# A change to a kernel

A Trainium2 kernel in raw Bass. Each change is traced through the code before it is run; then its result is given, and at the end why.

## The inputs

The reference program's inputs, by name, type and shape:

~~~text
x: float32 [32, 32, 128]
itok_B_0_8: int32 [32]
itok_B_0_2: int32 [32]
condB_tauraws: float32 [32]
cond_256: float32 [32, 32]
condB_bn2: float32 [32]
cond_1024: float32 [32, 128]
itok_B_0_7: int32 [32]
L0_cond_W1: float32 [10, 128, 32]
L0_cond_b1: float32 [10, 32]
L0_cond_W2: float32 [10, 32, 128]
L0_cond_b2: float32 [10, 128]
L0_cond_gamma: float32 [10, 128]
L0_cond_beta: float32 [10, 128]
L0_ffn_w_router: float32 [128, 16]
L0_ffn_w_fc: float32 [16, 128, 64]
L0_ffn_w_gate: float32 [16, 128, 64]
L0_ffn_w_proj: float32 [16, 64, 128]
L1_cond_W1: float32 [128, 32]
L1_cond_b1: float32 [32]
L1_cond_v: float32 [32]
L1_ffn_Wg: float32 [128, 8]
L1_ffn_W1: float32 [8, 128, 512]
L1_ffn_b1: float32 [8, 512]
L1_ffn_W2: float32 [8, 512, 128]
L1_ffn_b2: float32 [8, 128]
L2_cond_tau_ctx: float32 []
L2_cond_Wg: float32 [128, 256]
L2_cond_bg: float32 [128]
L2_cond_Wn1: float32 [32, 128]
L2_cond_bn1: float32 [32]
L2_cond_Wsoma: float32 [128, 128]
L2_cond_bsoma: float32 [128]
L2_cond_Wtemp: float32 [128, 128]
L2_cond_btemp: float32 [128]
L2_cond_Wout: float32 [128, 128]
L2_cond_gamma: float32 [128]
L2_cond_beta: float32 [128]
L2_ffn_U1: float32 [128, 32]
L2_ffn_V1: float32 [32, 512]
L2_ffn_b1: float32 [512]
L2_ffn_U2: float32 [512, 32]
L2_ffn_V2: float32 [32, 128]
L2_ffn_b2: float32 [128]
L3_cond_weight: float32 [8, 128, 128]
L3_cond_bias: float32 [8, 128]
L3_ffn_router_w: float32 [8, 128]
L3_ffn_gate_w: float32 [8, 128, 256]
L3_ffn_gate_b: float32 [8, 256]
L3_ffn_up_w: float32 [8, 128, 256]
L3_ffn_up_b: float32 [8, 256]
L3_ffn_down_w: float32 [8, 256, 128]
L3_ffn_down_b: float32 [8, 128]
~~~

## The kernel

This version passes the check below. Parts that the changes do not touch are left out, as marked.

~~~python
from contextlib import ExitStack
import concourse.bass as bass
from concourse import mybir
F32 = mybir.dt.float32
F32R = mybir.dt.float32r
BF16 = mybir.dt.bfloat16
I32 = mybir.dt.int32
U32 = mybir.dt.uint32
ALU = mybir.AluOpType
ACT = mybir.ActivationFunctionType
X_AXIS = mybir.AxisListType.X
P = 128
B, S, C = 32, 32, 128
N = B * S
TILES = N // P
BPT = P // S
HALF = 512
HALVES = N // HALF
LANGS, ADIM = 10, 32
LCH = (P, P, 64)
E0, H0, CAP = 16, 64, 4
SLOTS = E0 * CAP
E1, FF1 = 8, 512
FCH1 = FF1 // P
TOP1 = N * 2 // E1
RANK_PARTS = P // E1
DENSE1 = 2
SLOT_TILES = TOP1 // P
SPARSE1 = E1 - DENSE1
ROW1 = C + E1
BOUND = 128.0
ROUNDS = 8
D2 = 32
HN2 = 32
FF2, RK2 = 512, 32
FCH2 = FF2 // P
SUBJ = 8
E3, FF3 = 8, 256
FCH3 = FF3 // P
LAG_ORDER = list(range(1, 26)) + [0] + list(range(26, S))
TENSOR_LAGS = (0, 1, 4, 6, 9, 11, 14, 16, 19, 21, 23, 25)
TENSOR_STEPS = [i for i, lag in enumerate(LAG_ORDER) if lag in TENSOR_LAGS]
POOL_STEPS = [i for i in range(S) if i not in TENSOR_STEPS]
LAG_GROUP = 4
FILLERS = {"first inputs": 36, "layer 0 norm": 25, "expert choice": 70, "dispatch": 80, "softmax": 70,
           "sum over lags": 19, "layer 2 norm": 50}
NEG = -1.0e30
FAR = -(2.0 ** 100)
EPS = 1e-5
PACKS = {
# ... lines 51 to 73 left out
WIDTH = {pack: sum(w for _, w in fields) for pack, fields in PACKS.items()}
def bc(ap, axis, n):
    shape = list(ap.shape)
    shape.insert(axis, n)
    return ap.unsqueeze(axis).to_broadcast(shape)
def program(nc, dram, out):
    ctx = ExitStack()
    with ctx:
        def sb(name, shape, dt=F32):
            return ctx.enter_context(nc.sbuf_tensor(name, shape, dt))
        def sem(name):
            return ctx.enter_context(nc.semaphore(name))
        psum = ctx.enter_context(nc.psum_tensor("psum", [P, 8, HALF], F32))
# ... lines 87 to 89 left out
        rows_dram = nc.dram_tensor("token_rows", [N, ROW1], F32).ap()
        pos_dram = nc.dram_tensor("slot_of_token", [E1, N], BF16).ap()
        def field(pack, name):
            at = 0
            for f, w in PACKS[pack]:
                if f == name:
                    return packs[pack][:, at:at + w]
                at += w
            raise KeyError(name)
        ident, eye32, pidx = field("consts", "ident"), field("consts", "eye32"), field("early", "pidx")
# ... lines 100 to 106 left out
        far_h = sb("far_h", [LANGS, LANGS * ADIM], BF16)
        tri_batch_h = sb("tri_batch_h", [P, P], BF16)
        ones_batch_h = sb("ones_batch_h", [P, P], BF16)
        tri_all_h = sb("tri_all_h", [P, P], BF16)
        same_expert_h = sb("same_expert_h", [P, P], BF16)
        ones_h = sb("ones_h", [P, P], BF16)
        ones_f = sb("ones_f", [P, P])
        ids_f = sb("ids_f", [P, 3 * B])
        types_f = sb("types_f", [P, TILES])
        lang_b = sb("lang_b", [LANGS, B])
        lang_h = sb("lang_h", [LANGS, N], BF16)
        lang_f_rows = sb("lang_f_rows", [P, N])
        lang_f = lang_f_rows[0:LANGS, :]
# ... lines 120 to 130 left out
        with nc.sbuf_tensor("big", [P, 8 * N], F32) as big:
            pass
        with nc.sbuf_tensor("put_0", [P, SLOT_TILES, N], F32R) as put_0, \
                nc.sbuf_tensor("put_1", [P, SLOT_TILES, N], F32R) as put_1, \
                nc.sbuf_tensor("hid_s", [P, FCH1, TOP1], F32) as hid_s, \
                nc.sbuf_tensor("x_s", [P, 2, 2, TOP1], F32R) as x_s, \
                nc.sbuf_tensor("y_s", [P, 2, 2, SLOT_TILES, C], F32R) as y_s:
            pass
        put1 = (put_0, put_1)
        TURN_BANKS = (2, 5)
        OUT_BANKS = (6, 7)
# ... lines 142 to 148 left out
        with nc.sbuf_tensor("three", [P, 3 * N], F32) as three:
# ... lines 150 to 154 left out
        with nc.sbuf_tensor("res0", [P, TILES, C], F32) as res0:
# ... lines 156 to 161 left out
        with nc.sbuf_tensor("c0", [P, TILES, C], F32) as c0, \
                nc.sbuf_tensor("c0_ch", [P, N], F32) as c0_ch, \
                nc.sbuf_tensor("lg", [P, TILES, E0], F32) as lg:
# ... lines 165 to 183 left out
        with nc.sbuf_tensor("comb", [P, TILES, 2, E0, CAP], F32) as comb, \
                nc.sbuf_tensor("comb_t", [P, TILES, P], F32) as comb_t:
# ... lines 186 to 195 left out
        with nc.sbuf_tensor("slot_out", [P, B // 2, C], F32) as slot_out:
            pass
        pos_rows_a = sb("pos_rows_a", [P, 4, N], BF16)
        pos_rows = [pos_rows_a[:, n, :] for n in range(4)] + [pos_rows_b[:, n, :] for n in range(2)]
        pos_t = lang_h[0:E1, :]
        slot_want = sb("slot_want", [P, 8], BF16)
        slot_index = sb("slot_index", [P, SPARSE1, 8], U32)
# ... lines 203 to 234 left out
        with nc.sbuf_tensor("soft_e", [P, TILES, S], F32) as soft_e:
            pass
        sig1 = rows_out[:, :, C:ROW1]
        under_soft = sb("under_soft", [P, TILES * E1])
        gate1 = sb("gate1", [P, TILES, E1])
        chosen = sb("chosen", [P, TILES, E1])
        pos = sb("pos", [P, TILES, E1])
        soft_t = quarter[0][:, 0:N].rearrange("p (t i s) -> p t i s", t=TILES, i=BPT)
        rmax = sb("rmax", [P, TILES])
        rden = sb("rden", [P, TILES])
        pool_ch = sb("pool_ch", [P, N])
        xtok_pre = sem("xtok_pre")
        xtok_ready = sem("xtok_ready")
# ... lines 248 to 280 left out
        sig1_ready = sem("sig1_ready")
        gate1_ready = sem("gate1_ready")
        ptokt_ready = sem("ptokt_ready")
        ptok_ready = sem("ptok_ready")
        rows_stored = sem("rows_stored")
        pos_stored = sem("pos_stored")
        posrow_loaded = [sem("posrow_loaded_%d" % n) for n in range(3)]
        index_ready = sem("index_ready")
        xrows_loaded = [sem("xrows_loaded_%d" % n) for n in range(3)]
        xst_ready = sem("xst_ready")
        xshi_ready = sem("xshi_ready")
        xslo_ready = sem("xslo_ready")
        rank1_ready = sem("rank1_ready")
        pos_ready = sem("pos_ready")
        experts_t = sem("experts_t")
        experts_done = sem("experts_done")
# ... lines 297 to 309 left out
        y1_used = sem("y1_used")
# ... lines 311 to 328 left out
        def batch_half(ap, h):
            return ap[:, :].rearrange("p (s b) -> p s b", b=B)[:, :, h * B // 2:(h + 1) * B // 2]
# ... lines 331 to 391 left out
        def _(sp):
# ... lines 393 to 408 left out
            sp.wait_ge(ptok_ready, HALVES)
            sp.wait_ge(sig1_ready, 1)
            sp.dma_start(rows_dram.rearrange("(t p) c -> p t c", p=P), rows_out[:, :, :]).then_inc(rows_stored, 16)
            sp.wait_ge(experts_done, 2)
            sp.dma_start(pos_dram, pos_t[:, :]).then_inc(pos_stored, 16)
            sp.wait_ge(pos_stored, 16)
            for n in range(SPARSE1):
                sp.dma_start(pos_rows[n], pos_dram[DENSE1 + n:DENSE1 + n + 1, :].to_broadcast([P, N])
                             ).then_inc(posrow_loaded[min(n, 2)], 16)
            sp.wait_ge(loaded["ids"], 16)
            sp.wait_ge(ups_ready, 2 * SPARSE1)
            for b in range(B):
                subject = sp.value_load(ids_i[0:1, 2 * B + b:2 * B + b + 1], min_val=0, max_val=SUBJ - 1)
                sp.dma_start(subj_w[:, b, :], dram["subj_w"][bass.ds(subject, 1), :, :].rearrange("a h o -> (a h) o")
                             ).then_inc(subj_loaded, 16)
# ... lines 424 to 429 left out
        def _(pool):
            steps = [0]
            def chain(ins):
                steps[0] += 1
                ins.then_inc(pool_step, 1)
                pool.wait_ge(pool_step, steps[0])
# ... lines 436 to 438 left out
            pool.wait_ge(lang_ready, 2)
            nc.gpsimd.tensor_copy(lang_f[:, :].rearrange("l (b s) -> l b s", s=S), bc(lang_b[:, :], 2, S)
                                  ).then_inc(langf_ready, 1)
            pool.wait_ge(loaded["consts"], 16)
            pool.wait_ge(loaded["types"], 16)
            for dst, name in ((tri_batch_h, "tri_batch"), (ones_batch_h, "ones_batch"), (tri_all_h, "tri_all"),
                              (same_expert_h, "same_expert")):
                nc.gpsimd.tensor_copy(dst[:, :], field("consts", name))
            nc.gpsimd.tensor_scalar(subj_b[:, :], ids_f[0:SUBJ, 2 * B:3 * B], pidx[0:SUBJ, :], None, ALU.is_equal)
            chain(nc.gpsimd.tensor_copy(types_f[:, :], types_i[:, :]))
            chain(nc.gpsimd.tensor_scalar(type_sel[:, 0, :], types_f[:, :], 0.0, None, ALU.is_equal))
            chain(nc.gpsimd.tensor_scalar(type_sel[:, 1, :], types_f[:, :], 1.0, None, ALU.is_equal))
            chain(nc.gpsimd.tensor_tensor(type_sel[:, 2, :], type_sel[:, 0, :], type_sel[:, 1, :], ALU.add))
# ... lines 452 to 468 left out
            nc.gpsimd.tensor_scalar(decay[:, :], decay[:, :], alpha[:, 1:2], None, ALU.mult).then_inc(decay_ready, 1)
            def split(buf, at, weights):
                n = weights.shape[-1]
                chain(nc.gpsimd.tensor_copy(w_hi[:, buf, at:at + n], weights))
                return nc.gpsimd.tensor_tensor(w_lo[:, buf, at:at + n], weights,
                                               w_hi[:, buf, at:at + n].bitcast(F32), ALU.subtract)
            def split1(e):
                if e == 0:
                    pool.wait_ge(loaded["l1_w1"], 16)
                    pool.wait_ge(adapt_ready, 2)
                if 2 <= e < 2 + DENSE1:
                    pool.wait_ge(up1_ready, (e - 1) * FCH1 * HALVES)
                elif e >= 2:
                    pool.wait_ge(ups_ready, 2 * (e - 1 - DENSE1))
                split(e % 2, 0, field("l1_w1", "w1")[:, e * FF1:(e + 1) * FF1]).then_inc(w_split, 1)
            def negated_split(dst, part, mask):
                chain(nc.gpsimd.tensor_copy(dst, part))
                chain(nc.gpsimd.tensor_scalar(dst, dst.bitcast(F32), mask, None, ALU.mult))
                return nc.gpsimd.tensor_tensor(dst, dst.bitcast(F32), part, ALU.subtract)
            def lags(g):
                if g == 0:
                    pool.wait_ge(lag0_ready, 1)
                    for k in range(1, LAG_GROUP):
                        chain(nc.gpsimd.tensor_scalar(lag_f[:, k, :], lag_f[:, k - 1, :], alpha[:, 0:1], None, ALU.mult))
                else:
                    chain(nc.gpsimd.tensor_scalar(lag_f[:, :, :], lag_f[:, :, :], alpha_group[:, :], None, ALU.mult))
                negated_split(lag_w[:, g * LAG_GROUP:(g + 1) * LAG_GROUP, :], lag_f[:, :, :],
                              field("consts", "lo_w")).then_inc(lagw_ready, 1)
                pool.wait_ge(lagw_ready, g + 1)
# ... lines 498 to 501 left out
            split1(2)
            def gather_rows(n):
                pool.wait_ge(index_ready, n + 1)
                if n >= 3:
                    pool.wait_ge(xst_ready, n - 2)
                for s in range(SLOT_TILES):
                    nc.gpsimd.indirect_dma_start(
                        x_rows[:, n * SLOT_TILES + s, :], None, rows_dram,
                        bass.IndirectOffsetOnAxis(ap=slot_index[:, n, s:s + 1], axis=0)).then_inc(xrows_loaded[n % 3], 16)
            split1(3)
            pool.wait_ge(rows_stored, 16)
            gather_rows(0)
            gather_rows(1)
            for n in range(2, SPARSE1):
                gather_rows(n)
                split1(n + DENSE1)
            pool.wait_ge(loaded["l2_all"], 16)
            pool.wait_ge(ysplit_ready, SPARSE1)
            negated_split(v1_w[:, :], field("l2_all", "v1"), field("consts", "lo_w")).then_inc(lagw_ready, 1)
            for turn, i in enumerate(POOL_STEPS):
                if turn == 0:
                    continue
# ... lines 524 to 538 left out
        def _(pe):
            mm, tr = nc.tensor.matmul, nc.tensor.transpose
            def mm_split(dst, buf, at, cols):
                w = slice(at, at + P)
                mm(dst, w_hi[:, buf, w], x_hi[:, cols], start=True, stop=False)
                mm(dst, w_hi[:, buf, w], x_lo[:, cols], start=False, stop=False)
                return mm(dst, w_lo[:, buf, w], x_hi[:, cols], start=False, stop=True)
            def keep_warm(reason, bank):
                for _ in range(FILLERS[reason]):
                    mm(psum[:, bank, 0:P], ones_h[:, :], ones_h[:, :], start=True, stop=True)
# ... lines 549 to 554 left out
            for h in range(HALVES):
                cols = slice(h * HALF, (h + 1) * HALF)
                pe.wait_ge(loaded[("x_ch", "x_ch2")[h]], 16)
                for k, rows in enumerate(LCH):
                    dst = psum[0:rows, 3 * h + k, :]
                    mm(dst, w1[:, k * P:k * P + rows], x_ch[:, cols], start=True, stop=False)
                    if h == 0 and k == 0:
                        pe.wait_ge(lang_ready, 3)
                    mm(dst, far_h[:, k * P:k * P + rows], lang_h[:, cols], start=False, stop=True).then_inc(ad_ready, 1)
            pe.wait_ge(loaded["l0_small"], 16)
            pe.wait_ge(langf_ready, 1)
# ... lines 566 to 680 left out
            UNITS = FCH1 * HALVES
            def up1(u):
                e, k, h = units[u]
                if u >= 3:
                    pe.wait_ge(hid1_ready, u - 2)
                if k == 0 and h == 0:
                    pe.wait_ge(w_split, e + 1)
                mm_split(psum[:, u % 3, :], e % 2, k * P, slice(h * HALF, (h + 1) * HALF)).then_inc(up1_ready, 1)
            def down1(e, h, pair):
                bank = (3 if e == 0 else 0) + h
                if pair == 0:
                    pe.wait_ge(hid1_ready, (e + 1) * UNITS)
                for t in range(4 * h + 2 * pair, 4 * h + 2 * pair + 2):
                    for k in range(FCH1):
                        at = (e * FCH1 + k) * C
                        last = mm(psum[:, bank, (t % 4) * C:(t % 4 + 1) * C], hid[:, e, k, t * P:(t + 1) * P],
                                  field("l1_w2", "w2")[:, at:at + C], start=(k == 0), stop=(k == FCH1 - 1))
                if pair == 1:
                    last.then_inc(y1_ready, 1)
# ... lines 700 to 708 left out
            for r in range(ROUNDS):
                pe.wait_ge(enough_ready, r + 1)
                mm(psum[:, 6, 0:1], same_expert_h[:, :], enough_h[:, :], start=True, stop=True).then_inc(count_ready, 1)
                if r < 4:
                    for u in range(3 * r + 2, 3 * r + 5):
# ... lines 714 to 730 left out
            def ranks(bank, flags_h):
                mm(psum[:, bank, 0:TILES * E1], tri_all_h[:, :], flags_h[:, :], start=True, stop=False)
                for t in range(TILES - 1):
                    last = mm(psum[:, bank, (t + 1) * E1:TILES * E1].rearrange("p (a e) -> p a e", e=E1),
                              ones_h[:, :], bc(flags_h[:, t * E1:(t + 1) * E1], 1, TILES - 1 - t), start=False,
                              stop=(t == TILES - 2))
                return last
# ... lines 738 to 743 left out
            last.then_inc(rank1_ready, 1)
            down1(1, 0, 0)
            pe.wait_ge(choice_ready, 3)
            ranks(6, chosen_h).then_inc(rank1_ready, 1)
            down1(1, 0, 1)
            pe.wait_ge(pos_ready, 1)
            for t in range(TILES):
                last = tr(psum[0:E1, 5 + t // 4, (t % 4) * P:(t % 4 + 1) * P], pos[:, t, :], ident)
                if t % 4 == 3:
                    last.then_inc(experts_t, 1)
            down1(1, 1, 0)
            down1(1, 1, 1)
            pe.wait_ge(gate1_ready, 1)
            for t in range(TILES):
                if t == 4:
                    pe.wait_ge(experts_done, 1)
                last = tr(psum[0:E1, (7, 5)[t // 4], (t % 4) * P:(t % 4 + 1) * P], gate1[:, t, :], ident)
                if t % 4 == 3:
                    last.then_inc(experts_t, 1)
            def turn_slots(n):
                pe.wait_ge(xrows_loaded[n % 3], 16 * SLOT_TILES * (n // 3 + 1))
                if n >= 2:
                    pe.wait_ge(xslo_ready, n - 1)
                for s in range(SLOT_TILES):
                    last = tr(psum[:, TURN_BANKS[n % 2], s * P:(s + 1) * P], x_rows[:, n * SLOT_TILES + s, 0:C], ident)
                last.then_inc(xst_ready, 1)
            def ups1(n):
                e = DENSE1 + n
                pe.wait_ge(w_split, e + 1)
                pe.wait_ge(xshi_ready, n + 1)
                if n == 0:
                    pe.wait_ge(y1_used, 2)
                for k in range(FCH1):
                    if k % 2 == 0 and n >= 1:
                        pe.wait_ge(hids_ready, FCH1 * (n - 1) + k + 2)
                    dst = psum[:, 3 + k // 2, (k % 2) * TOP1:(k % 2 + 1) * TOP1]
                    w = slice(k * P, (k + 1) * P)
                    mm(dst, w_lo[:, e % 2, w], x_s[:, n % 2, 0, :], start=True, stop=False)
                    mm(dst, w_hi[:, e % 2, w], x_s[:, n % 2, 0, :], start=False, stop=False)
                    if k == 0:
                        pe.wait_ge(xslo_ready, n + 1)
                    last = mm(dst, w_hi[:, e % 2, w], x_s[:, n % 2, 1, :], start=False, stop=True)
                    if k % 2 == 1:
                        last.then_inc(ups_ready, 1)
            def downs1(n):
                e = DENSE1 + n
                if n >= 2:
                    pe.wait_ge(ysplit_ready, n - 1)
                pe.wait_ge(hids_ready, FCH1 * (n + 1))
                for s in range(SLOT_TILES):
                    for k in range(FCH1):
                        at = (e * FCH1 + k) * C
                        last = mm(psum[:, OUT_BANKS[n % 2], s * C:(s + 1) * C], hid_s[:, k, s * P:(s + 1) * P],
                                  field("l1_w2", "w2")[:, at:at + C], start=(k == 0), stop=(k == FCH1 - 1))
                last.then_inc(ys_ready, 1)
            def scatter1(n):
                pe.wait_ge(ysplit_ready, n + 1)
                pe.wait_ge(put_ready, n + 1)
                for h in range(HALVES):
                    for s in range(SLOT_TILES):
                        at = max(s * P, h * HALF)
                        end = min(s * P + N - P, (h + 1) * HALF)
                        for part in range(2):
                            last = mm(psum[:, h, at - h * HALF:end - h * HALF], y_s[:, n % 2, part, s, :],
                                      put1[n % 2][:, s, at:end], start=False,
                                      stop=(n == SPARSE1 - 1 and s == SLOT_TILES - 1 and part == 1))
                    if n == SPARSE1 - 1:
                        last.then_inc(x2t_ready, 1)
                    elif h == 1:
                        last.then_inc(put_used, 1)
            pe.wait_ge(loaded["l2_all"], 16)
            def others1(h):
                if h == 0:
                    pe.wait_ge(experts_done, 4)
                    pe.wait_ge(y1_used, 4)
                mm(psum[:, h, :], field("l1_small", "b2")[0:E1, :], gate1_t[:, h * HALF:(h + 1) * HALF],
                   start=True, stop=False)
                for t in range(4 * h, 4 * h + 4):
                    mm(psum[:, h, (t % 4) * P:(t % 4 + 1) * P], x_tok[:, t, :], ident, start=False, stop=False)
            others1(0)
            others1(1)
            turn_slots(0)
            turn_slots(1)
            for n in range(SPARSE1):
                ups1(n)
                if n >= 1 and n + 1 < SPARSE1:
                    turn_slots(n + 1)
                if n >= 1:
                    scatter1(n - 1)
                downs1(n)
            scatter1(SPARSE1 - 1)
            l2 = lambda name: field("l2_all", name)
            halves = [slice(h * HALF, (h + 1) * HALF) for h in range(HALVES)]
            for h, cols in enumerate(halves):
                pe.wait_ge(x2ch_ready, h + 1)
                mm(psum[0:HN2, 4 + h, :], l2("wn1"), x_ch[:, cols], start=True, stop=True).then_inc(net_pre, 1)
            for h, cols in enumerate(halves):
# ... lines 841 to 845 left out
            for h, cols in enumerate(halves):
                mm(psum[:, h, :], l2("wg_x"), x_ch[:, cols], start=True, stop=False)
                mm(psum[:, h, :], l2("wg_ctx"), ctx_ch[:, cols], start=False, stop=True).then_inc(wg_pre, 1)
            pe.wait_ge(mod_ready, 2)
            pe.wait_ge(wg_ready, 2)
            pe.wait_ge(soma_ready, 2)
            pe.wait_ge(lagw_ready, S // LAG_GROUP)
            def add_step(i):
                turn = TENSOR_STEPS.index(i)
                first, final = turn == 0, i == TENSOR_STEPS[-1]
                start = 0 if first else LAG_ORDER[i] * B
                pe.wait_ge(prod_ready, i + 1)
                for h in range(HALVES):
                    at = max(start, h * HALF)
                    if at < (h + 1) * HALF:
                        last = mm(psum[:, 6 + h, at - h * HALF:HALF], ident,
                                  prod_t[:, turn % 2, at - start:(h + 1) * HALF - start], start=first, stop=final)
                last.then_inc(added, 1)
# ... lines 864 to 948 left out
            def up3(u):
                e, k, h = units3[u]
                if k == 0 and h == 0:
                    pe.wait_ge(w_split, e + 9)
                if u == 1:
                    pe.wait_ge(lg3_used, 1)
                if u >= 2:
                    pe.wait_ge(silu3_ready, u - 1)
                mm_split(psum[:, u % 2, :], e % 2, k * P, halves[h]).then_inc(g3_ready, 1)
                if u >= 2:
                    pe.wait_ge(hid3_ready, u - 1)
                mm_split(psum[:, 2 + u % 2, :], e % 2, FF3 + k * P, halves[h]).then_inc(u3_ready, 1)
            def down3(e, h):
                pe.wait_ge(hid3_ready, (e + 1) * UNITS3 - 1 + h)
                turn = e if e <= 1 else e + 1
                if turn >= 1:
                    pe.wait_ge(y3_used, 2 * (turn - 1) + h + 1)
                for t in range(4 * h, 4 * h + 4):
                    for k in range(FCH3):
                        at = (e * FCH3 + k) * C
                        last = mm(psum[:, 4 + h, (t % 4) * C:(t % 4 + 1) * C], hid[:, 0, (e % 2) * 2 + k, t * P:(t + 1) * P],
                                  field("l3_down", "down")[:, at:at + C], start=(k == 0), stop=(k == FCH3 - 1))
                last.then_inc(y3_ready, 1)
# ... lines 972 to 994 left out
        def _(act):
# ... lines 996 to 1044 left out
            for h in range(HALVES):
                act.wait_ge(xtok_pre, h + 1)
                nc.scalar.activation(x_tok[:, 4 * h:4 * h + 4, :], psum[:, 2 + h, :].rearrange("p (t c) -> p t c", c=C),
                                     ACT.Copy).then_inc(xtok_ready, 1)
            for h, cols in enumerate(halves):
                act.wait_ge(attn_ready, h + 1)
# ... lines 1051 to 1054 left out
            act.wait_ge(pooled_ready, 1)
            nc.scalar.activation(pool_ch[:, halves[0]], psum[:, 0, :], ACT.Copy).then_inc(poolch_act, 1)
            for h, cols in enumerate(halves):
                act.wait_ge((poolch_act, poolch_dve)[h], 1)
                nc.scalar.activation(x_hi[:, cols], pool_ch[:, cols], ACT.Copy).then_inc(xhi_ready, 1)
            units = [(e, k, h) for e in range(DENSE1) for k in range(FCH1) for h in range(HALVES)]
            UNITS = FCH1 * HALVES
# ... lines 1062 to 1067 left out
                                     ).then_inc(hid1_ready, 1)
            for h in range(HALVES):
                tiles = slice(4 * h, 4 * h + 4)
                src = psum[:, (5, 7)[h], :].rearrange("p (t c) -> p t c", c=C)
                act.wait_ge(ptokt_ready, h + 1)
                nc.scalar.activation(rows_out[:, tiles, 0:C], src, ACT.Copy).then_inc(ptok_ready, 1)
            for h, cols in enumerate(halves):
                act.wait_ge(experts_t, h + 1)
                nc.scalar.activation(pos_t[0:E1, cols], psum[0:E1, 5 + h, :], ACT.Copy).then_inc(experts_done, 1)
            for h, cols in enumerate(halves):
                act.wait_ge(experts_t, h + 3)
                nc.scalar.activation(gate1_t[:, cols], psum[0:E1, (7, 5)[h], :], ACT.Copy).then_inc(experts_done, 1)
            def slots_hi(n):
                act.wait_ge(xst_ready, n + 1)
                if n >= 2:
                    act.wait_ge(ups_ready, 2 * (n - 1))
                nc.scalar.activation(x_s[:, n % 2, 0, :], psum[:, TURN_BANKS[n % 2], 0:TOP1], ACT.Copy
                                     ).then_inc(xshi_ready, 1)
            slots_hi(0)
            slots_hi(1)
            for n in range(SPARSE1):
                for k in range(FCH1):
                    act.wait_ge(ups_ready, 2 * n + k // 2 + 1)
                    if k == 0 and n >= 1:
                        act.wait_ge(ys_ready, n)
                    at = (DENSE1 + n) * FCH1 + k
                    nc.scalar.activation(hid_s[:, k, :], psum[:, 3 + k // 2, (k % 2) * TOP1:(k % 2 + 1) * TOP1],
                                         ACT.Gelu, bias=field("l1_small", "b1")[:, at:at + 1]).then_inc(hids_ready, 1)
                if n >= 1 and n + 1 < SPARSE1:
                    slots_hi(n + 1)
                act.wait_ge(ys_ready, n + 1)
                if n >= 2:
                    act.wait_ge(put_used, n - 1)
                for s in range(SLOT_TILES):
                    gate = x_rows[:, n * SLOT_TILES + s, C + DENSE1 + n:C + DENSE1 + n + 1]
                    nc.scalar.activation(y_s[:, n % 2, 0, s, :], psum[:, OUT_BANKS[n % 2], s * C:(s + 1) * C],
                                         ACT.Copy, scale=gate).then_inc(yhi_ready, 1)
            l2 = lambda name: field("l2_all", name)
            for h, cols in enumerate(halves):
                act.wait_ge(x2t_ready, h + 1)
                nc.scalar.activation(x_ch[:, cols], psum[:, h, :], ACT.Copy).then_inc(x2ch_ready, 1)
            for h, cols in enumerate(halves):
                act.wait_ge(net_pre, h + 1)
# ... lines 1111 to 1146 left out
            for h, cols in enumerate(halves):
                act.wait_ge(low_pre, h + 3)
                nc.scalar.activation(low2[:, cols], psum[:, 4 + h, :], ACT.Copy).then_inc(low2_ready, 1)
            for h in range(HALVES):
                act.wait_ge(z_ready, h + 1)
                nc.scalar.activation(z_tok[:, 4 * h:4 * h + 4, :], psum[:, h, :].rearrange("p (t c) -> p t c", c=C),
                                     ACT.Copy).then_inc(ztok_ready, 1)
            for h in range(HALVES):
                act.wait_ge(xtok_pre, h + 3)
# ... lines 1156 to 1177 left out
        def _(dve):
# ... lines 1179 to 1181 left out
            def chain(ins):
                steps[0] += 1
                ins.then_inc(dve_step, 1)
                dve.wait_ge(dve_step, steps[0])
            def layer_stats(src, tiles=range(TILES)):
                for t in tiles:
                    last = nc.vector.bn_stats(bn_s[:, t, :], src(t))
                chain(last)
                for t in tiles:
                    last = nc.vector.bn_aggr(bn_m[:, t, :], bn_s[:, t, :])
                last.then_inc(var_ready, 1)
# ... lines 1193 to 1213 left out
            def affine0(h):
                tiles = slice(4 * h, 4 * h + 4)
                dve.wait_ge(affine_ready, h + 1)
                affine = psum[:, 2 * h:2 * h + 2, :].rearrange("p b (t a c) -> p (b t) a c", a=2, c=C)
                chain(tt(res0[:, tiles, :], affine[:, :, 0, :], res0[:, tiles, :], ALU.mult))
                tt(c0[:, tiles, :], affine[:, :, 1, :], res0[:, tiles, :], ALU.add).then_inc(norm_ready, 1)
# ... lines 1220 to 1234 left out
            def first_best(src, best, onehot, iota, n):
                chain(red(best[:, :], src[:, :, 0:n], X_AXIS, ALU.max))
                chain(tt(eqm[:, :, 0:n], src[:, :, 0:n], bc(best[:, :], 2, n), ALU.is_equal))
                chain(tt(eqm[:, :, 0:n], eqm[:, :, 0:n], bc(iota, 1, TILES), ALU.mult))
                chain(red(pick[:, :], eqm[:, :, 0:n], X_AXIS, ALU.min))
                return tt(onehot[:, :, 0:n], bc(iota, 1, TILES), bc(pick[:, :], 2, n), ALU.is_equal)
# ... lines 1241 to 1329 left out
            dve.wait_ge(ltok_ready, 1)
            nc.vector.tensor_copy(ltok[:, :, :].rearrange(flat), psum[:, 6, 0:TILES * E1]).then_inc(ltok_done, 1)
            for r in range(ROUNDS):
                width = 2 * BOUND / 16.0 ** (r + 1)
# ... lines 1334 to 1349 left out
            chain(tt(tied[:, :, :], tied[:, :, :], sure[:, :, :], ALU.subtract))
            nc.vector.tensor_copy(tied_h[:, :], tied[:, :, :].rearrange(flat)).then_inc(tied_ready, 1)
            dve.wait_ge(rank1_ready, 1)
            chain(ts(room[:, :], psum[:, 7, HALF - E1:HALF], -1.0, float(TOP1), ALU.mult, ALU.add))
            chain(tt(chosen[:, :, :], psum[:, 7, 0:TILES * E1].rearrange("p (t e) -> p t e", e=E1),
                     bc(room[:, :], 1, TILES), ALU.is_le))
            chain(tt(chosen[:, :, :], chosen[:, :, :], tied[:, :, :], ALU.mult))
            chain(tt(chosen[:, :, :], chosen[:, :, :], sure[:, :, :], ALU.add))
            nc.vector.tensor_copy(chosen_h[:, :], chosen[:, :, :].rearrange(flat)).then_inc(choice_ready, 1)
            dve.wait_ge(sig1_ready, 1)
            tt(gate1[:, :, :], chosen[:, :, :], sig1, ALU.mult).then_inc(gate1_ready, 1)
            dve.wait_ge(rank1_ready, 2)
            tt(pos[:, :, :].rearrange(flat), psum[:, 6, 0:TILES * E1], chosen[:, :, :].rearrange(flat), ALU.mult
               ).then_inc(pos_ready, 1)
            dve.wait_ge(pos_ready, 1)
            dve.wait_ge(gate1_ready, 1)
            def output1(e):
                for h in range(HALVES):
                    dve.wait_ge(y1_ready, 2 * e + h + 1)
                    if e >= 1:
                        dve.wait_ge(y1_used, 2 * (e - 1) + h + 1)
                    bank = (3 if e == 0 else 0) + h
                    for t in range(4 * h, 4 * h + 4):
                        last = stt(x_tok[:, t, :], psum[:, bank, (t % 4) * C:(t % 4 + 1) * C], gate1[:, t, e:e + 1],
                                   x_tok[:, t, :], ALU.mult, ALU.add)
                    last.then_inc(y1_used, 1)
            def find_slots(n):
                dve.wait_ge(posrow_loaded[min(n, 2)], 16 if n < 2 else 16 * (SPARSE1 - 2))
                nc.vector.max_index(slot_index[:, n, :], slot_want[:, :], pos_rows[n]).then_inc(index_ready, 1)
            def make_put(n):
                if n >= 2:
                    dve.wait_ge(put_used, n - 1)
                for s in range(SLOT_TILES):
                    cols = slice(s * P, s * P + N - P)
                    last = ts(put1[n % 2][:, s, cols], pos_rows[n][:, cols], field("consts", "slot_row")[:, s:s + 1],
                              None, ALU.is_equal)
                last.then_inc(put_ready, 1)
            def slots_lo(n):
                dve.wait_ge(xshi_ready, n + 1)
                tt(x_s[:, n % 2, 1, :], psum[:, TURN_BANKS[n % 2], 0:TOP1], x_s[:, n % 2, 0, :].bitcast(F32),
                   ALU.subtract).then_inc(xslo_ready, 1)
            def gated_rest(n):
                dve.wait_ge(yhi_ready, SLOT_TILES * (n + 1))
                for s in range(SLOT_TILES):
                    gate = x_rows[:, n * SLOT_TILES + s, C + DENSE1 + n:C + DENSE1 + n + 1]
                    last = stt(y_s[:, n % 2, 1, s, :], psum[:, OUT_BANKS[n % 2], s * C:(s + 1) * C], gate,
                               y_s[:, n % 2, 0, s, :].bitcast(F32), ALU.mult, ALU.subtract)
                last.then_inc(ysplit_ready, 1)
            output1(0)
            output1(1)
            find_slots(0)
            find_slots(1)
            make_put(0)
            slots_lo(0)
            slots_lo(1)
            find_slots(2)
            find_slots(3)
            make_put(1)
            for n in range(SPARSE1):
                if n + 4 < SPARSE1:
                    find_slots(n + 4)
                if n >= 1 and n + 1 < SPARSE1:
                    slots_lo(n + 1)
                gated_rest(n)
                if n + 2 < SPARSE1:
                    make_put(n + 2)
            halves = [slice(h * HALF, (h + 1) * HALF) for h in range(HALVES)]
            dve.wait_ge(decay_ready, 1)
            dve.wait_ge(x2ch_ready, 2)
            nc.vector.tensor_tensor_scan(ctx_ch[:, :], decay[:, :], x_ch[:, :], 0.0, ALU.mult, ALU.add
# ... lines 1420 to 1492 left out
            def first3():
                dve.wait_ge(lg_ready, 2)
                nc.vector.tensor_copy(lg[:, :, 0:n], psum[:, 3, 0:TILES * n].rearrange("p (t e) -> p t e", e=n)
                                      ).then_inc(lg3_used, 1)
                dve.wait_ge(lg3_used, 1)
                chain(first_best(lg, top1, oh1, iota8, n))
            def second3():
                chain(stt(rest[:, :, 0:n], oh1[:, :, 0:n], NEG, lg[:, :, 0:n], ALU.mult, ALU.add))
                chain(first_best(rest, top2, oh2, iota8, n))
                tt(rest[:, :, 0:n], lg[:, :, 0:n], bc(top1[:, :], 2, n), ALU.subtract).then_inc(rest_ready, 1)
            def kept3():
                dve.wait_ge(exp_ready, 3)
                red(exsum[:, :], ex[:, :, 0:n], X_AXIS, ALU.add)
                chain(tt(eqm[:, :, 0:n], oh1[:, :, 0:n], oh2[:, :, 0:n], ALU.add))
                nc.vector.reciprocal(rsum[:, :], exsum[:, :])
                chain(tt(prob[:, :, 0:n], ex[:, :, 0:n], eqm[:, :, 0:n], ALU.mult))
                chain(tt(prob[:, :, 0:n], prob[:, :, 0:n], bc(rsum[:, :], 2, n), ALU.mult))
                chain(red(exsum[:, :], prob[:, :, 0:n], X_AXIS, ALU.add))
            def gates3():
                chain(ts(exsum[:, :], exsum[:, :], 1e-9, None, ALU.add))
                chain(nc.vector.reciprocal(rsum[:, :], exsum[:, :]))
                tt(gate3[:, :, :], prob[:, :, 0:n], bc(rsum[:, :], 2, n), ALU.mult).then_inc(gate3_ready, 1)
                dve.wait_ge(gate3_ready, 1)
            units3 = [(e, k, h) for e in range(E3) for k in range(FCH3) for h in range(HALVES)]
            UNITS3 = FCH3 * HALVES
            def hidden3(u):
                e, k, h = units3[u]
                dve.wait_ge(silu3_ready, u + 1)
                dve.wait_ge(u3_ready, u + 1)
                if e >= 2 and u % UNITS3 == 0:
                    dve.wait_ge(y3_ready, 2 * (e - 2) + 2 + (2 if e >= 4 else 0))
                stt(hid[:, 0, (e % 2) * 2 + k, halves[h]], psum[:, 2 + u % 2, :],
                    field("l3_small", "up_b")[:, e * FCH3 + k:e * FCH3 + k + 1], silu3[:, u % 2, :],
                    ALU.add, ALU.mult).then_inc(hid3_ready, 1)
            def bias3(h):
                dve.wait_ge(y3_ready, 4 + h + 1)
                dve.wait_ge(y3_used, 2 + h + 1)
                tt(x_tok[:, 4 * h:4 * h + 4, :], psum[:, 4 + h, :].rearrange("p (t c) -> p t c", c=C),
                   x_tok[:, 4 * h:4 * h + 4, :], ALU.add).then_inc(y3_used, 1)
            def output3(g):
                e, h = g // 2, g % 2
                turn = e if e <= 1 else e + 1
                dve.wait_ge(y3_ready, 2 * turn + h + 1)
                if turn >= 1:
                    dve.wait_ge(y3_used, 2 * (turn - 1) + h + 1)
                for t in range(4 * h, 4 * h + 4):
                    last = stt(x_tok[:, t, :], psum[:, 4 + h, (t % 4) * C:(t % 4 + 1) * C], gate3[:, t, e:e + 1],
                               x_tok[:, t, :], ALU.mult, ALU.add)
                last.then_inc(y3_used, 1)
# ... lines 1542 to 1562 left out
def layouts(inputs):
    import numpy as np
    f = {k: np.asarray(v) for k, v in inputs.items()}
    def rows(a, n=P):
        a = np.asarray(a)
        return np.concatenate([a, np.zeros((n - a.shape[0],) + a.shape[1:], a.dtype)]) if a.shape[0] < n else a
    def col(a):
        return rows(np.asarray(a).reshape(-1, 1))
    def cols(a):
        return np.asarray(a).reshape(-1, P).T
    def kmajor(a):
        return a.transpose(1, 0, 2).reshape(a.shape[1], -1)
    def chunked(a):
        return a.reshape(-1, P, a.shape[-1]).transpose(1, 0, 2).reshape(P, -1)
# ... lines 1577 to 1581 left out
    fields = {
        "early": {"far": rows(np.where(own, 0.0, FAR)), "pidx": p[:, None], "eps": np.full((P, 1), EPS)},
        "l0_w1": {"w1": kmajor(f["L0_cond_W1"]), "b1": cols(rows(f["L0_cond_b1"].reshape(-1), 3 * P))},
        "consts": {
# ... lines 1586 to 1591 left out
            "iota16": np.tile(np.arange(E0) - E0, (P, 1)), "iota8": np.tile(np.arange(E3) - E3, (P, 1)),
# ... lines 1593 to 1604 left out
        "l1_small": {
            "w1c": f["L1_cond_W1"], "b1c": col(f["L1_cond_b1"]), "v": col(f["L1_cond_v"]),
            "router": np.tile(f["L1_ffn_Wg"], (1, RANK_PARTS)), "b1": cols(f["L1_ffn_b1"]),
# ... lines 1608 to 1611 left out
        "l2_decay": {
            "blend": np.tile(f["cond_1024"].T, (1, 4)), "taus": col(np.tile(f["condB_tauraws"].reshape(-1), 4)),
            "tau_ctx": np.tile(f["L2_cond_tau_ctx"].reshape(1, 1), (P, 1)),
        },
        "l2_all": {
            "wg_x": f["L2_cond_Wg"][:, 0:C].T, "wg_ctx": f["L2_cond_Wg"][:, C:2 * C].T, "bg": col(f["L2_cond_bg"]),
            "wn1": f["L2_cond_Wn1"].T, "bn1": col(f["L2_cond_bn1"]), "wn2": rows(np.tile(f["cond_256"].T, (1, 4))),
            "bn2": col(np.tile(f["condB_bn2"].reshape(-1), 4)), "wtemp": f["L2_cond_Wtemp"].T,
            "btemp": col(f["L2_cond_btemp"]), "wsoma": f["L2_cond_Wsoma"].T, "bsoma": col(f["L2_cond_bsoma"]),
            "wout": f["L2_cond_Wout"].T, "gamma": col(f["L2_cond_gamma"]), "beta": col(f["L2_cond_beta"]),
            "u1": np.tile(f["L2_ffn_U1"], (1, 4)), "v1": np.tile(f["L2_ffn_V1"], (4, 1)), "b1": cols(f["L2_ffn_b1"]),
            "u2": chunked(f["L2_ffn_U2"]), "v2": np.tile(f["L2_ffn_V2"], (4, 1)), "b2": col(f["L2_ffn_b2"]),
# ... lines 1624 to 1635 left out
        for (name, width), part in zip(names, parts):
# ... lines 1637 to 1641 left out
    arrays["ids"] = np.ascontiguousarray(np.tile(ids[None, :], (P, 1)))
    arrays["slot_no"] = np.tile(1 + np.arange(TOP1, dtype=np.float32), (P, 1))
# ... lines 1644 to 1648 left out
def kernel(**inputs):
    import concourse.bacc as bacc
    from concourse.bass_utils import run_bass_kernel_spmd
    arrays = layouts(inputs)
    nc = bacc.Bacc("TRN2", target_bir_lowering=False, num_devices=1)
    dram = {name: nc.dram_tensor("in_" + name, a.shape, mybir.dt.from_np(a.dtype), kind="ExternalInput").ap()
            for name, a in arrays.items()}
    out = nc.dram_tensor("out", (B, S, C), F32, kind="ExternalOutput").ap()
    program(nc, dram, out)
    r = run_bass_kernel_spmd(nc, [{"in_" + name: a for name, a in arrays.items()}], core_ids=[0])
    return r.results[0]["out"]
~~~

## The check

Each version is built for the chip and then run in the instruction-level simulator with its race detector on. The run must end, and the outputs must be finite and agree with the reference within bounds. A version can fail by a data race, a semaphore race, a deadlock, NaN or inf, wrong values, a read of memory that it has not written, or a refusal by the build. The simulator fills memory that was never written with NaN and refuses most reads of bytes that still belong to an earlier tile. The race detector takes semaphore waits and drains, with what follows from them, as order. Queue order serves between TensorE's matmuls and transposes, except in the row-tile case below; on another engine it does not order a compute instruction's write after an earlier compute instruction's read, whatever the distance. It also counts as data races, when nothing orders them, two engines on one PSUM bank and 32-partition quadrant, reads included; two matmuls from different row tiles of one tiling mode into one bank and quadrant; and two Pool instructions in which different Q7 cores both read or both write the same 16 partitions, the cores being counted from each operand's start partition. A wait on an engine's compute instruction covers its earlier compute instructions. Most reads of SBUF or PSUM bytes last written under another tensor's name are refused, padding included.

## Change 1, to the kernel above

~~~diff
--- before.py
+++ after.py
@@ -28,6 +28,8 @@
 SLOT_TILES = TOP1 // P
 SPARSE1 = E1 - DENSE1
 ROW1 = C + E1
+EARLY1 = 2
+SPREAD_BANKS = ((2, 7), (5, 6))
 BOUND = 128.0
 ROUNDS = 8
 D2 = 32
@@ -110,6 +112,7 @@
         tri_all_h = sb("tri_all_h", [P, P], BF16)
         same_expert_h = sb("same_expert_h", [P, P], BF16)
         ones_h = sb("ones_h", [P, P], BF16)
+        ident_h = sb("ident_h", [P, P], BF16)
         ones_f = sb("ones_f", [P, P])
         ids_f = sb("ids_f", [P, 3 * B])
         types_f = sb("types_f", [P, TILES])
@@ -238,7 +241,8 @@
         under_soft = sb("under_soft", [P, TILES * E1])
         gate1 = sb("gate1", [P, TILES, E1])
         chosen = sb("chosen", [P, TILES, E1])
-        pos = sb("pos", [P, TILES, E1])
+        pos_h = sb("pos_h", [P, TILES, E1], BF16)
+        under_pos = sb("under_pos", [P, TILES * E1 // 2])
         soft_t = quarter[0][:, 0:N].rearrange("p (t i s) -> p t i s", t=TILES, i=BPT)
         rmax = sb("rmax", [P, TILES])
         rden = sb("rden", [P, TILES])
@@ -284,7 +288,9 @@
         ptok_ready = sem("ptok_ready")
         rows_stored = sem("rows_stored")
         pos_stored = sem("pos_stored")
-        posrow_loaded = [sem("posrow_loaded_%d" % n) for n in range(3)]
+        posrow_spread = sem("posrow_spread")
+        posrow_half = sem("posrow_half")
+        posrow_loaded = sem("posrow_loaded")
         index_ready = sem("index_ready")
         xrows_loaded = [sem("xrows_loaded_%d" % n) for n in range(3)]
         xst_ready = sem("xst_ready")
@@ -412,9 +418,9 @@
             sp.wait_ge(experts_done, 2)
             sp.dma_start(pos_dram, pos_t[:, :]).then_inc(pos_stored, 16)
             sp.wait_ge(pos_stored, 16)
-            for n in range(SPARSE1):
+            for n in range(EARLY1, SPARSE1):
                 sp.dma_start(pos_rows[n], pos_dram[DENSE1 + n:DENSE1 + n + 1, :].to_broadcast([P, N])
-                             ).then_inc(posrow_loaded[min(n, 2)], 16)
+                             ).then_inc(posrow_loaded, 16)
             sp.wait_ge(loaded["ids"], 16)
             sp.wait_ge(ups_ready, 2 * SPARSE1)
             for b in range(B):
@@ -442,7 +448,7 @@
             pool.wait_ge(loaded["consts"], 16)
             pool.wait_ge(loaded["types"], 16)
             for dst, name in ((tri_batch_h, "tri_batch"), (ones_batch_h, "ones_batch"), (tri_all_h, "tri_all"),
-                              (same_expert_h, "same_expert")):
+                              (same_expert_h, "same_expert"), (ident_h, "ident")):
                 nc.gpsimd.tensor_copy(dst[:, :], field("consts", name))
             nc.gpsimd.tensor_scalar(subj_b[:, :], ids_f[0:SUBJ, 2 * B:3 * B], pidx[0:SUBJ, :], None, ALU.is_equal)
             chain(nc.gpsimd.tensor_copy(types_f[:, :], types_i[:, :]))
@@ -510,11 +516,10 @@
                         bass.IndirectOffsetOnAxis(ap=slot_index[:, n, s:s + 1], axis=0)).then_inc(xrows_loaded[n % 3], 16)
             split1(3)
             pool.wait_ge(rows_stored, 16)
-            gather_rows(0)
-            gather_rows(1)
-            for n in range(2, SPARSE1):
+            for n in range(SPARSE1):
                 gather_rows(n)
-                split1(n + DENSE1)
+                if n >= 2:
+                    split1(n + DENSE1)
             pool.wait_ge(loaded["l2_all"], 16)
             pool.wait_ge(ysplit_ready, SPARSE1)
             negated_split(v1_w[:, :], field("l2_all", "v1"), field("consts", "lo_w")).then_inc(lagw_ready, 1)
@@ -747,16 +752,26 @@
             ranks(6, chosen_h).then_inc(rank1_ready, 1)
             down1(1, 0, 1)
             pe.wait_ge(pos_ready, 1)
+            def spread_row(n):
+                for h in (1, 0):
+                    for t in range(4 * h, 4 * h + 4):
+                        last = mm(psum[:, SPREAD_BANKS[n][h], (t % 4) * P:(t % 4 + 1) * P],
+                                  pos_h[:, t, DENSE1 + n:DENSE1 + n + 1].to_broadcast([P, P]), ident_h[:, :],
+                                  start=True, stop=True)
+                    last.then_inc(posrow_spread, 1)
+            for n in range(EARLY1):
+                spread_row(n)
+            down1(1, 1, 0)
+            pe.wait_ge(y1_used, 2)
             for t in range(TILES):
-                last = tr(psum[0:E1, 5 + t // 4, (t % 4) * P:(t % 4 + 1) * P], pos[:, t, :], ident)
+                last = mm(psum[0:E1, 3 + t // 4, (t % 4) * P:(t % 4 + 1) * P], pos_h[:, t, :], ident_h[:, :],
+                          start=True, stop=True)
                 if t % 4 == 3:
                     last.then_inc(experts_t, 1)
-            down1(1, 1, 0)
             down1(1, 1, 1)
             pe.wait_ge(gate1_ready, 1)
+            pe.wait_ge(posrow_half, 2 * EARLY1)
             for t in range(TILES):
-                if t == 4:
-                    pe.wait_ge(experts_done, 1)
                 last = tr(psum[0:E1, (7, 5)[t // 4], (t % 4) * P:(t % 4 + 1) * P], gate1[:, t, :], ident)
                 if t % 4 == 3:
                     last.then_inc(experts_t, 1)
@@ -800,13 +815,13 @@
                 pe.wait_ge(ysplit_ready, n + 1)
                 pe.wait_ge(put_ready, n + 1)
                 for h in range(HALVES):
-                    for s in range(SLOT_TILES):
+                    for s in (h, 1 - h):
                         at = max(s * P, h * HALF)
                         end = min(s * P + N - P, (h + 1) * HALF)
                         for part in range(2):
                             last = mm(psum[:, h, at - h * HALF:end - h * HALF], y_s[:, n % 2, part, s, :],
-                                      put1[n % 2][:, s, at:end], start=False,
-                                      stop=(n == SPARSE1 - 1 and s == SLOT_TILES - 1 and part == 1))
+                                      put1[n % 2][:, s, at:end], start=(n == 0 and h == 1 and s == 1 and part == 0),
+                                      stop=(n == SPARSE1 - 1 and s == 1 - h and part == 1))
                     if n == SPARSE1 - 1:
                         last.then_inc(x2t_ready, 1)
                     elif h == 1:
@@ -817,20 +832,19 @@
                     pe.wait_ge(experts_done, 4)
                     pe.wait_ge(y1_used, 4)
                 mm(psum[:, h, :], field("l1_small", "b2")[0:E1, :], gate1_t[:, h * HALF:(h + 1) * HALF],
-                   start=True, stop=False)
+                   start=(h == 0), stop=False)
                 for t in range(4 * h, 4 * h + 4):
                     mm(psum[:, h, (t % 4) * P:(t % 4 + 1) * P], x_tok[:, t, :], ident, start=False, stop=False)
+            turn_slots(0)
             others1(0)
-            others1(1)
-            turn_slots(0)
-            turn_slots(1)
             for n in range(SPARSE1):
                 ups1(n)
-                if n >= 1 and n + 1 < SPARSE1:
+                if n + 1 < SPARSE1:
                     turn_slots(n + 1)
                 if n >= 1:
                     scatter1(n - 1)
                 downs1(n)
+            others1(1)
             scatter1(SPARSE1 - 1)
             l2 = lambda name: field("l2_all", name)
             halves = [slice(h * HALF, (h + 1) * HALF) for h in range(HALVES)]
@@ -1071,9 +1085,13 @@
                 src = psum[:, (5, 7)[h], :].rearrange("p (t c) -> p t c", c=C)
                 act.wait_ge(ptokt_ready, h + 1)
                 nc.scalar.activation(rows_out[:, tiles, 0:C], src, ACT.Copy).then_inc(ptok_ready, 1)
+            for n in range(EARLY1):
+                act.wait_ge(posrow_spread, 2 * n + 2)
+                nc.scalar.activation(pos_rows[n][:, 0:HALF], psum[:, SPREAD_BANKS[n][0], :], ACT.Copy
+                                     ).then_inc(posrow_half, 1)
             for h, cols in enumerate(halves):
                 act.wait_ge(experts_t, h + 1)
-                nc.scalar.activation(pos_t[0:E1, cols], psum[0:E1, 5 + h, :], ACT.Copy).then_inc(experts_done, 1)
+                nc.scalar.activation(pos_t[0:E1, cols], psum[0:E1, 3 + h, :], ACT.Copy).then_inc(experts_done, 1)
             for h, cols in enumerate(halves):
                 act.wait_ge(experts_t, h + 3)
                 nc.scalar.activation(gate1_t[:, cols], psum[0:E1, (7, 5)[h], :], ACT.Copy).then_inc(experts_done, 1)
@@ -1084,7 +1102,6 @@
                 nc.scalar.activation(x_s[:, n % 2, 0, :], psum[:, TURN_BANKS[n % 2], 0:TOP1], ACT.Copy
                                      ).then_inc(xshi_ready, 1)
             slots_hi(0)
-            slots_hi(1)
             for n in range(SPARSE1):
                 for k in range(FCH1):
                     act.wait_ge(ups_ready, 2 * n + k // 2 + 1)
@@ -1093,7 +1110,7 @@
                     at = (DENSE1 + n) * FCH1 + k
                     nc.scalar.activation(hid_s[:, k, :], psum[:, 3 + k // 2, (k % 2) * TOP1:(k % 2 + 1) * TOP1],
                                          ACT.Gelu, bias=field("l1_small", "b1")[:, at:at + 1]).then_inc(hids_ready, 1)
-                if n >= 1 and n + 1 < SPARSE1:
+                if n + 1 < SPARSE1:
                     slots_hi(n + 1)
                 act.wait_ge(ys_ready, n + 1)
                 if n >= 2:
@@ -1359,9 +1376,13 @@
             dve.wait_ge(sig1_ready, 1)
             tt(gate1[:, :, :], chosen[:, :, :], sig1, ALU.mult).then_inc(gate1_ready, 1)
             dve.wait_ge(rank1_ready, 2)
-            tt(pos[:, :, :].rearrange(flat), psum[:, 6, 0:TILES * E1], chosen[:, :, :].rearrange(flat), ALU.mult
+            tt(pos_h[:, :, :].rearrange(flat), psum[:, 6, 0:TILES * E1], chosen[:, :, :].rearrange(flat), ALU.mult
                ).then_inc(pos_ready, 1)
-            dve.wait_ge(pos_ready, 1)
+            for n in range(EARLY1):
+                dve.wait_ge(posrow_spread, 2 * n + 2)
+                nc.vector.tensor_copy(pos_rows[n][:, HALF:N], psum[:, SPREAD_BANKS[n][1], :]).then_inc(posrow_half, 1)
+                dve.wait_ge(posrow_half, 2 * n + 2)
+                nc.vector.max_index(slot_index[:, n, :], slot_want[:, :], pos_rows[n]).then_inc(index_ready, 1)
             dve.wait_ge(gate1_ready, 1)
             def output1(e):
                 for h in range(HALVES):
@@ -1374,7 +1395,7 @@
                                    x_tok[:, t, :], ALU.mult, ALU.add)
                     last.then_inc(y1_used, 1)
             def find_slots(n):
-                dve.wait_ge(posrow_loaded[min(n, 2)], 16 if n < 2 else 16 * (SPARSE1 - 2))
+                dve.wait_ge(posrow_loaded, 16 * (SPARSE1 - EARLY1))
                 nc.vector.max_index(slot_index[:, n, :], slot_want[:, :], pos_rows[n]).then_inc(index_ready, 1)
             def make_put(n):
                 if n >= 2:
@@ -1397,19 +1418,15 @@
                 last.then_inc(ysplit_ready, 1)
             output1(0)
             output1(1)
-            find_slots(0)
-            find_slots(1)
+            slots_lo(0)
             make_put(0)
-            slots_lo(0)
-            slots_lo(1)
             find_slots(2)
-            find_slots(3)
             make_put(1)
             for n in range(SPARSE1):
-                if n + 4 < SPARSE1:
-                    find_slots(n + 4)
-                if n >= 1 and n + 1 < SPARSE1:
+                if n + 1 < SPARSE1:
                     slots_lo(n + 1)
+                if n + 3 < SPARSE1:
+                    find_slots(n + 3)
                 gated_rest(n)
                 if n + 2 < SPARSE1:
                     make_put(n + 2)
~~~

### Trace

1. The diff, hunk by hunk.
   - Constants: `EARLY1 = 2`, `SPREAD_BANKS = ((2, 7), (5, 6))`.
   - Buffers: `ident_h` is added. `pos` (F32) becomes `pos_h` (BF16) plus the pad `under_pos`.
   - Semaphores: the list `posrow_loaded[3]` becomes `posrow_spread`, `posrow_half` and a single `posrow_loaded`.
   - SP: DMA broadcasts only for rows n = 2..5.
   - Pool: fills `ident_h`; the gather loop is folded into one.
   - PE: `spread_row(0)` and `spread_row(1)` use banks 7, 2, 6, 5. Position transposes become matmuls in banks 3 and 4 after `y1_used` 2. Gate transposes wait for `posrow_half` 4 and drop the `experts_done` 1 wait.
   - PE: `scatter1` gets a new s order and a new start flag. `others1(1)` moves to the end. `turn_slots(1)` moves after `ups1(0)`.
   - ACT: copies the first halves of rows 0 and 1, reads banks 3 and 4, and calls `slots_hi(1)` later.
   - DVE: writes `pos_h`, copies the second halves, runs two early `max_index`, and reorders its slot work.

2. Does BF16 lose positions? The values are ranks times a 0/1 choice, at most TOP1 = 256. Every integer up to 256 is exact in BF16. The output `pos_h` is in SBUF, so the 4-byte PSUM write rule is not touched. `under_pos` has 32 F32 = 128 bytes and `pos_h` 64 BF16 = 128 bytes, together the 256 bytes of the old `pos`.

3. Does the spread matmul compute a row broadcast? The stationary operand has `pos_h[k, t, e]` in every column m, and the moving operand is `ident_h`. Then out[m, j] = pos_h[j, t, e] for all m, which is the row wanted. Both operands are BF16 and the output is F32, 128 columns within one bank. `ident_h` is written by Pool beside `tri_all_h`, before the `chain` waits. PE's wait on those constants is in left-out lines, but `ranks` already reads `tri_all_h` from the same Pool loop. The `ident_h` copy comes later in that loop, so which count PE waits for is not visible.

4. Are the spread banks free?
   - Bank 2 was read by ACT for `up1` units. `down1(1, 0, 0)` waits `hid1_ready` 2 * 16 = 32 if e = 1 (total units 32), so all of them are read.
   - Bank 7 was read by DVE for `room` and `chosen`, then `choice_ready` 3 is waited for.
   - Bank 6 was read for `pos_h`; `pos_ready` 1 closes it.
   - Banks 5 and 7 also served `ptok`. `ranks` reused bank 7 after that, with its wait in left-out lines; ACT's copy for h = 1 follows h = 0, so a wait on it would cover bank 5.

5. Who reads the spread banks, and who overwrites them? For n = 0, DVE reads bank 7 and ACT bank 2; for n = 1, DVE reads 6 and ACT 5. Both wait `posrow_spread, 2 * n + 2`. Only PE increments it, once per half: 1 (bank 7), 2 (bank 2), 3 (bank 6), 4 (bank 5). Gate transposes rewrite 7 and 5 only after `posrow_half` 4, the total of all four copies. `turn_slots(0)` on bank 2 and `downs1` on 6 come after that same wait.

6. Can `posrow_half` tell its increments apart at the smaller wait? The two producers are:
   - ACT: `nc.scalar.activation(pos_rows[n][:, 0:HALF], ...).then_inc(posrow_half, 1)` after `act.wait_ge(posrow_spread, 2 * n + 2)`.
   - DVE: `nc.vector.tensor_copy(pos_rows[n][:, HALF:N], ...).then_inc(posrow_half, 1)`, then `dve.wait_ge(posrow_half, 2 * n + 2)`.

   The first DVE trip waits for 2, meaning A0 and D0. What holds A1 back? ACT's second trip waits only for `posrow_spread` 4. PE issues `spread_row(1)` straight after `spread_row(0)`, with no wait on D0. So PE can reach 4 while D0 is in flight, and A0 and A1 then raise `posrow_half` to 2 with D0 unfinished. The wait at 2 can be met by {A0, D0} or {A0, A1}.

7. Does another line order D0 before `max_index` of row 0? The instruction reads all of `pos_rows[0]`, including columns 512..1023 from D0. It stands behind D0 on the same engine, but the Trainium skill's VectorE page warns that the DRAIN does not make a same-engine read-after-write safe; the semaphore is needed. Nor does any line put A1 after the wait. Symmetrically {D0, A0} is only the usual timing. The wait is ambiguous on its face: A1, an increment by ACT, is ordered neither after the DVE wait nor after D0, and it can satisfy the wait in D0's place. At the second trip the target 4 equals all four increments, so that one is sound, as is PE's wait for 4.

8. Position matmuls in banks 3 and 4: `pe.wait_ge(y1_used, 2)` says DVE has read expert 0's outputs there. DVE reaches `output1(0)` after `posrow_spread` 4, `posrow_half` 4 and `gate1_ready`, all obtainable before PE's wait, so there is no cycle. ACT's reads of 3 and 4 precede `experts_done` 4, which `others1(0)` waits for before `ups1(0)`.

9. `scatter1(0)` on bank 1: with h = 1 the order is s = 1, then 0. For s = 1, at = 512 and end = 1024, so the start matmul covers all 512 columns. Then s = 0 covers 512..895. `others1(1)` has `start=False` and adds. Bank 1's last reader, `output1(1)`, is covered by `y1_used` 4. For h = 0, s = 0 and then s = 1 add to `others1(0)`. The final stops match: s = 1 at h = 0, s = 0 at h = 1.

10. Slot pipeline: `slots_lo(0)` needs `xshi_ready` 1, from gather 0 and `index_ready` 1. Gather 2 needs `find_slots(2)`, after `make_put(0)`. `turn_slots(2)` at trip 1 needs `xslo_ready` 1. `split1(4)` needs `ups_ready` 2, given by `ups1(0)`. Middle trip n = 3: `turn_slots(4)` waits for `xslo_ready` 3, and DVE gives it at its trip 1. Last: `find_slots(5)` at DVE trip 2, and `split1(7)` needs `ups_ready` 8. No cycle appears. `turn_slots(1)` on bank 5 comes after `experts_done` 4.

11. Row loads: `posrow_loaded` receives 4 * 16 = 64, and `find_slots` waits for 64, the full total. That closes cleanly.

12. Weighing: values, banks, progress and the later waits hold on the printed lines. The fault is `dve.wait_ge(posrow_half, 2)`, met by either D0 or A1 beside A0, independent of the timing actually seen. A data race on the second half of `pos_rows[0]` is its consequence, but the ambiguous wait comes before the read. The forecast is a semaphore race on `posrow_half`.

Verdict before the run: it fails with a semaphore race (chance of passing: 8 in 100).

### Result

The version failed with a semaphore race.

~~~text
SemaphoreRace: DVE (I-3291) waits for semaphore $180 posrow_half >= 2, which can be met by DVE (I-3289) (incremented it to 1), Activation (I-2722) (incremented it to 2) and also by Activation (I-2722) (incremented it to 2), Activation (I-2724) (incremented it to 3): on hardware the wait may pass after either.
~~~

## Trying a fix

Step 6 found it: the wait of DVE I-3291 for `posrow_half` 2 counts D0 (I-3289) and A0 (I-2722), but A0 and A1 (I-2724) also meet it. A count per row would do, so that A1 cannot stand in for D0.

~~~diff
--- before.py
+++ after.py
@@ -290,5 +290,5 @@
         pos_stored = sem("pos_stored")
         posrow_spread = sem("posrow_spread")
-        posrow_half = sem("posrow_half")
+        posrow_half = [sem("posrow_half_%d" % n) for n in range(EARLY1)]
         posrow_loaded = sem("posrow_loaded")
         index_ready = sem("index_ready")
@@ -771,5 +771,6 @@
             down1(1, 1, 1)
             pe.wait_ge(gate1_ready, 1)
-            pe.wait_ge(posrow_half, 2 * EARLY1)
+            for n in range(EARLY1):
+                pe.wait_ge(posrow_half[n], 2)
             for t in range(TILES):
                 last = tr(psum[0:E1, (7, 5)[t // 4], (t % 4) * P:(t % 4 + 1) * P], gate1[:, t, :], ident)
@@ -1089,5 +1090,5 @@
                 act.wait_ge(posrow_spread, 2 * n + 2)
                 nc.scalar.activation(pos_rows[n][:, 0:HALF], psum[:, SPREAD_BANKS[n][0], :], ACT.Copy
-                                     ).then_inc(posrow_half, 1)
+                                     ).then_inc(posrow_half[n], 1)
             for h, cols in enumerate(halves):
                 act.wait_ge(experts_t, h + 1)
@@ -1381,6 +1382,6 @@
             for n in range(EARLY1):
                 dve.wait_ge(posrow_spread, 2 * n + 2)
-                nc.vector.tensor_copy(pos_rows[n][:, HALF:N], psum[:, SPREAD_BANKS[n][1], :]).then_inc(posrow_half, 1)
-                dve.wait_ge(posrow_half, 2 * n + 2)
+                nc.vector.tensor_copy(pos_rows[n][:, HALF:N], psum[:, SPREAD_BANKS[n][1], :]).then_inc(posrow_half[n], 1)
+                dve.wait_ge(posrow_half[n], 2)
                 nc.vector.max_index(slot_index[:, n, :], slot_want[:, :], pos_rows[n]).then_inc(index_ready, 1)
             dve.wait_ge(gate1_ready, 1)
~~~

Each `posrow_half[n]` now receives exactly two increments, one from ACT and one from DVE, and every wait on it asks for both, so no other set can meet it. PE still waits for all four copies before it rewrites banks 7 and 5. One more semaphore is taken. The remaining risk is a fault hidden behind the first, likely in buffers laid out on unprinted lines, since `gather_rows(0)` may now start earlier. Chance of passing: 83 in 100.

The patched version passed the check.

The run confirms that a count per row removes the message; the patched version was not run on a chip. The patch cures the fault: `max_index` of row 0 must now wait for both halves of its own row. It gives up none of the change, and for the check no other place needs mending. The forecast's doubt about buffers was a guess at left-out lines, and no fault showed there. Against change 1 the patch can only hold `gather_rows(0)` back, since `max_index` of row 0 waits for more.

## Why change 1 failed

An increment that a wait does not count, but that can stand in for an unfinished one that it does, is safe only when it is ordered after that wait, or after the increments that the wait counts. ACT's second copy was ordered after neither the wait nor DVE's first copy.

A chip is exposed: if the wait passes early, `max_index` may read the tail of `pos_rows[0]` stale. That outcome on a chip is not run. In the passing kernel, rows 0 and 1 each had their own semaphore fed by one DMA.

The trace in hindsight. Steps 6 and 7 decided it, and both hold.

Step 4 is false in "waits `hid1_ready` 2 * 16 = 32 if e = 1 (total units 32)": `UNITS` is 4 * 2 = 8, so the wait is 2 * 8 = 16, and the units total 2 * 4 * 2 = 16. Its conclusion stands, as all units are still covered.

Step 3 on `ident_h` and step 4 on the earlier use of banks 5 and 7 rested on left-out lines. Those parts stand unchanged in the patched version, so its simulator run settles them for the check, not for the chip.

To carry over. When more than one producer increments a semaphore, check for each wait below the full total whether an increment that it does not count, such as one engine's next-trip increment in a loop, can stand in for an unfinished one that it does; the final wait for the full total can be sound while an earlier one is not.
